# A change to a kernel

A Trainium2 kernel in raw Bass. Each change is traced through the code before it is run; then its result is given, and at the end why.

## The inputs

From the reference program:

~~~python
kernel_name = 'mk_gnn_ffn_d2_gnn_r16_0528b3'
~~~

The reference program's inputs, by name, type and shape:

~~~text
x: float32 [3125, 256]
src: int32 [50000]
dst: int32 [50000]
edge_type_16: int32 [50000]
edge_weight1: float32 [50000, 1]
L0_gnn_weight: float32 [16, 256, 256]
L0_ffn_gate_w: float32 [256, 16]
L0_ffn_gate_b: float32 [16]
L0_ffn_w1: float32 [16, 256, 512]
L0_ffn_w2: float32 [16, 256, 512]
L0_ffn_w3: float32 [16, 512, 256]
L1_gnn_W1: float32 [256, 256]
L1_gnn_a_src1: float32 [8, 32]
L1_gnn_a_dst1: float32 [8, 32]
L1_gnn_b1: float32 [256]
L1_gnn_W2: float32 [256, 256]
L1_gnn_a_src2: float32 [8, 32]
L1_gnn_a_dst2: float32 [8, 32]
L1_gnn_b2: float32 [256]
L1_ffn_sW1: float32 [256, 256]
L1_ffn_sb1: float32 [256]
L1_ffn_sW2: float32 [256, 128]
L1_ffn_sb2: float32 [128]
L1_ffn_sW3: float32 [128, 256]
L1_ffn_sb3: float32 [256]
L1_ffn_eW1: float32 [4, 256, 128]
L1_ffn_eb1: float32 [4, 128]
L1_ffn_eW2: float32 [4, 128, 64]
L1_ffn_eb2: float32 [4, 64]
L1_ffn_eW3: float32 [4, 64, 256]
L1_ffn_eb3: float32 [4, 256]
L1_ffn_gW: float32 [256, 4]
L1_ffn_gb: float32 [4]
~~~

## The kernel

This version passes the check below. Parts that the changes do not touch are left out, as marked.

~~~python
from contextlib import ExitStack
from itertools import islice
import concourse.bass as bass
from concourse import mybir
F32 = mybir.dt.float32
BF16 = mybir.dt.bfloat16
F32R = mybir.dt.float32r
I32 = mybir.dt.int32
U32 = mybir.dt.uint32
ALU = mybir.AluOpType
ACT = mybir.ActivationFunctionType
AX = mybir.AxisListType.X
P = 128
N = 3125
NT = 25
NP = NT * P
E = 50000
EW = 2 * P
ET = 196
S = 224
NS = NT + 1
SU = ET + NT
D = 256
R = 16
# ... lines 25 to 29 left out
HW = 33
MSG = 8 * HW
ROW = MSG + 8
HID = 512
MT = (2 * NP + R * (P - 1)) // P
GT = 5
NGR = NT // GT
NG = 8
LAG = 7
# ... lines 39 to 44 stand in the diff
        self.n = 0
    def put(self, ins):
        ins.then_inc(self.sem, 1)
        self.n += 1
        return self.n
# ... lines 50 to 57 left out
def build(nc, a, out):
    with ExitStack() as ctx:
        def sb(name, shape, dt=F32):
            return ctx.enter_context(nc.sbuf_tensor(name, shape, dt))
        def sem(name):
            return ctx.enter_context(nc.semaphore(name))
        def sems(name, n):
            return [sem(f"{name}{i}") for i in range(n)]
        def dram(name, shape, dt=F32):
            return nc.dram_tensor(name, shape, dt, kind="Internal").ap()
# ... lines 68 to 75 stand in the diff
        SE = {k: dram("se_" + k, [ET, EW], F32 if k == "nrm" else I32) for k in names}
        RD = dram("rd", [S, EW])
        DLD = dram("dld", [S, EW], BF16)
        REC = dram("rec", [E, 4], I32)
        X = sb("X", [P, NS, D])
        with nc.sbuf_tensor("XTr", [P, 2, NP], F32R) as XTr:
            pass
        XT = sb("XT", [P, 2, NP])
        ident = sb("ident", [P, P])
        iorow = sb("iorow", [P, P])
        iocol = sb("iocol", [P, 1])
# ... lines 87 to 89 left out
        ioi = sb("ioi", [P, P], I32)
        ioc = sb("ioc", [P, 1], I32)
        ios = sb("ios", [P, 4], I32)
        idx1T = sb("idx1T", [P, 512], I32)
        srcT = sb("srcT", [P, 512], I32)
# ... lines 95 to 97 left out
        doff = {m: sb(f"doff{m}", [1, S], I32) for m in (8, 48, D, MSG)}
# ... lines 99 to 102 left out
        ARENA = 34050
# ... lines 104 to 110 left out
        arena = sb("arena", [P, ARENA])
        top = [0]
        def take(n, dt=F32):
            v = arena[:, top[0]:top[0] + n]
            top[0] += n
            assert top[0] <= ARENA, top[0]
            return v if dt == F32 else v.bitcast(dt)
# ... lines 118 to 123 left out
        dv, ac, pl = Own(sem("own_dve")), Own(sem("own_act")), Own(sem("own_pool"))
# ... lines 125 to 133 left out
        d_x = sems("d_x", NGR)
        mv_ok, sq_ok, xn_ok, tp_ok, xt_ok = (sem(n) for n in ("mv_ok", "sq_ok", "xn_ok", "tp_ok", "xt_ok"))
        LN0, LN1, LN2, ELU, LN3 = (NT * k for k in range(5))
# ... lines 137 to 145 left out
        def dve_const():
            vec.memset(X[:, NT - 1:NS, :], 0.0).then_inc(k_ok, 1)
# ... lines 148 to 150 left out
            vec.tensor_copy(iorow[:, :], ioi[:, :]).then_inc(k_ok, 1)
            vec.tensor_copy(iorowb[:, :], ioi[:, :]).then_inc(k_ok, 1)
            vec.tensor_copy(iocol[:, :], ioc[:, :]).then_inc(k_ok, 1)
            vec.wait_ge(k_ok, CONST)
        def sp_x():
            for g in range(NGR):
                t0, t1 = g * GT, min(g * GT + GT, NT - 1)
                sync.dma_start(X[:, t0:t1, :], a["x"][t0 * P:t1 * P, :].rearrange("(t p) d -> p t d", p=P)).then_inc(d_x[g], 16)
            sync.wait_ge(k_ok, 1)
            sync.dma_start(X[0:N - (NT - 1) * P, NT - 1, :], a["x"][(NT - 1) * P:N, :]).then_inc(d_x[NGR - 1], 16)
        def dve_norm(L, before, keep=None, after=None):
            for g in range(NGR + 1):
# ... lines 163 to 174 left out
                vec.wait_ge(sq_ok, MV[L] // GT + g)
# ... lines 176 to 178 left out
                for i in range((g - 1) * GT, g * GT):
# ... lines 180 to 182 left out
                    vec.tensor_scalar(dst, X[:, i, :], mv[:, i, 0:1], rstd[:, i:i + 1], ALU.subtract,
                                      ALU.mult).then_inc(xn_ok, 1)
                if after:
                    after(g - 1)
        def pe_turn(L, i, src, ready):
            b = 5 + i % 3
            if ready:
                ten.wait_ge(xn_ok, ready)
# ... lines 191 to 208 left out
        def act_norm(L, then=None):
            for g in range(NGR + 1):
                if g < NGR:
                    act.wait_ge(mv_ok, MV[L] + (g + 1) * GT)
                    act.activation(rstd[:, g * GT:(g + 1) * GT], mv[:, g * GT:(g + 1) * GT, 1], ACT.Sqrt,
                                   bias=epsc[:, 0:1]).then_inc(sq_ok, 1)
                if g == 0:
                    continue
                for i in range((g - 1) * GT, g * GT):
                    act_turned(L, i)
                    if then and i > 1:
                        then(i - 2)
            if then:
                for i in (NT - 2, NT - 1):
                    then(i)
        def dve_norm0():
            dve_norm(LN0, lambda g: vec.wait_ge(d_x[g], 32 if g == NGR - 1 else 16))
        base0 = top[0]
# ... lines 227 to 246 left out
        top[0] = base1
# ... lines 248 to 266 left out
        d_w, d_tr = sems("d_w", 4), sems("d_tr", 2)
# ... lines 268 to 321 left out
        def pe_rows(i):
            c = i % 2
            ten.wait_ge(xl_ok, i + 1)
            for j in range(8):
# ... lines 326 to 338 left out
                for n, (x, k, w) in enumerate(terms):
                    mm = ten.matmul(B[b][:, :], x[c][:, k, :], w[:, k, 2 * j:2 * j + 2, :].rearrange("p r d -> p (r d)"),
# ... lines 341 to 356 left out
        def dve_rows(i):
            c = i % 2
            xs = XT[:, :, i * P:(i + 1) * P]
# ... lines 360 to 365 left out
        top[0] = base_sort
# ... lines 367 to 407 left out
        def dve_sort():
            own = Own(sem("sort_own"))
            def step(ins):
                vec.wait_ge(own.sem, own.put(ins))
# ... lines 412 to 417 left out
            for j in range(RL):
                vec.scalar_tensor_tensor(H[0:RW], V[0:RW], Kf[:, j:j + 1], H[0:RW], ALU.is_equal, ALU.add).then_inc(s_hi, 1)
# ... lines 420 to 441 left out
        def pe_tables(i):
# ... lines 443 to 455 left out
            elif i == 7:
                for n, (src, dst) in enumerate(tabs):
# ... lines 458 to 462 left out
                    for g in range(4):
                        mm = ten.transpose(B[b][:, g * P:(g + 1) * P], src[:, g // 2, g % 2 * P:(g % 2 + 1) * P], ident[:, :])
                    mm.then_inc(e_pe, 1)
        def dve_tables(i):
            def step(ins):
                vec.wait_ge(dv.sem, dv.put(ins))
# ... lines 469 to 471 left out
            elif i == 3:
# ... lines 473 to 480 left out
                for g in range(2):
                    vec.tensor_scalar(diag[:, g, :], ident[:, :], ff[:, g:g + 1], None, ALU.mult).then_inc(k_ok, 1)
            elif i == 4:
# ... lines 484 to 490 left out
                vec.tensor_scalar(df, df, float(NT), None, ALU.min).then_inc(k_ok, 1)
                vec.wait_ge(k_ok, SHIFT)
                dv.put(vec.tensor_scalar(d128, df, float(P), None, ALU.mult))
            elif i == 5:
# ... lines 495 to 503 left out
                vec.scalar_tensor_tensor(i1, rows["src"], float(R), rows["rel"], ALU.mult, ALU.add).then_inc(q_ok, 1)
# ... lines 505 to 511 left out
                vec.tensor_scalar(rr, ne[:, :, 0:EW], -BIG, None, ALU.mult).then_inc(q_ok, 1)
# ... lines 513 to 517 left out
        def pool_tables():
# ... lines 519 to 524 left out
            for k in names:
                for g in range(2):
                    m = P if g == 0 else S - P
                    pool.indirect_dma_start(rows[k][0:m, g, :], None, SE[k],
                                            bass.IndirectOffsetOnAxis(ap=ti[0:m, g:g + 1], axis=0)).then_inc(d_rw, 16)
# ... lines 530 to 560 left out
        top[0] = base0
        Gr = take(NG * 2 * D).rearrange("p (n a d) -> p n a d", n=NG, a=2)
        OHr = take(NG * 2 * P).rearrange("p (n a d) -> p n a d", n=NG, a=2)
        top[0] = max(top[0], 16384)
        zer = take(D)
        xf = X[:, :, :].rearrange("p t d -> p (t d)")
        xo = Offsets(vec, rv, D, (NS - 1) * D)
        d_g = sems("d_g", NG)
        d_zg, oh_r, gm_ok, ga_ok = (sem(n) for n in ("d_zg", "oh_r", "gm_ok", "ga_ok"))
        def pool_gather():
# ... lines 571 to 574 left out
            for s in range(SU):
                n = s % NG
                if s >= NG:
                    pool.wait_ge(gm_ok, (s - NG) // GS + 1)
                for h in range(2):
                    q = 2 * s + h
                    pool.indirect_dma_start(Gr[:, n, h, :], None, TR,
                                            bass.IndirectOffsetOnAxis(ap=idx1T[:, q:q + 1], axis=0)).then_inc(d_g[n], 16)
        def pe_gather():
            ten.wait_ge(ev_ok, 8 * NT)
            for s in range(SU):
                n = s % NG
                ten.wait_ge(d_g[n], 32 * (s // NG + 1))
                ten.wait_ge(oh_r, 2 * s + 2)
                if s >= NG:
                    ten.wait_ge(ga_ok, s - NG + 1)
                ten.matmul(B[n][:, 0:D], OHr[:, n, 0, :], Gr[:, n, 0, :], start=True, stop=False)
                mm = ten.matmul(B[n][:, 0:D], OHr[:, n, 1, :], Gr[:, n, 1, :], start=False, stop=True)
                if s % GS == GS - 1 or s == SU - 1:
                    mm.then_inc(gm_ok, 1)
        def dve_gather():
            vec.wait_ge(tm_ok, 8 * NT)
            vec.memset(zer, 0.0).then_inc(k_ok, 1)
            vec.wait_ge(tb_ok, 4)
            for s in range(SU + LAG):
                if s < SU:
                    n = s % NG
                    if s >= NG:
                        vec.wait_ge(gm_ok, (s - NG) // GS + 1)
                    for h in range(2):
                        q = 2 * s + h
                        vec.tensor_scalar(OHr[:, n, h, :], iorow[:, :], dlT[:, q:q + 1], nrmT[:, q:q + 1], ALU.is_equal,
                                          ALU.mult).then_inc(oh_r, 1)
                if s >= LAG:
# ... lines 609 to 612 left out
                        vec.wait_ge(ga_ok, q)
                    o = xf[:, bass.ds(xo.at(q), D)]
                    ins = vec.tensor_tensor(o, o, B[q % NG][:, 0:D], ALU.add)
                    ins.wait_op(gm_ok, q // GS + 1, "sem-ge")
# ... lines 617 to 626 stand in the diff
        bb2 = [take(D) for _ in range(2)]
        tad = take((NS + CH) * 8)
        raw_at = top[0]
        sW1 = take(2 * D).rearrange("p (k c) -> p k c", k=2)
# ... lines 631 to 636 left out
        raw_end = top[0]
        gB = take(4)
        sb1 = take(2)
        sb2 = take(1)
        eb1 = take(4)
        eb2 = take(2)
        B5 = take(D)
# ... lines 644 to 652 stand in the diff
        w3h, w3l = ([parts[:, n + (2 * i + c) * m:n + (2 * i + c + 1) * m].rearrange("p (k d) -> p k d", k=4)
# ... lines 654 to 659 stand in the diff
        gbb = take(R)
        lg, i8, i8f, tmp = by_tile(R), by_tile(8, U32), by_tile(8), by_tile(2)
# ... lines 662 to 684 stand in the diff
        tn_ok, tc_ok, w3h_ok, w3_ok, u1_ok, u2_ok, si_ok, hd_ok, hh_ok, hl_ok, dn_ok, yo_ok, cb_ok = (sem(n) for n in (
            "tn_ok", "tc_ok", "w3h_ok", "w3_ok", "u1_ok", "u2_ok", "si_ok", "hd_ok", "hh_ok", "hl_ok", "dn_ok", "yo_ok", "cb_ok"))
        D_FW = 18 * 16
        def flat(v):
            return v.rearrange("p t r -> p (t r)")
        def rows_of(v, n):
            return v.rearrange("p (o r) -> p o r", o=1).to_broadcast([P, n, R])
        def step(ins):
            vec.wait_ge(dv.sem, dv.put(ins))
        def dve_softmax(x, w, tmp, nth):
            n = x.shape[1]
            step(vec.tensor_reduce(tmp[:, :, 0], x, AX, ALU.max))
            vec.tensor_tensor(x, x, tmp[:, :, 0:1].to_broadcast([P, n, w]), ALU.subtract).then_inc(ex_in, 1)
# ... lines 698 to 700 left out
            step(vec.tensor_tensor(x, x, tmp[:, :, 1:2].to_broadcast([P, n, w]), ALU.mult))
        def act_exp(x, nth):
            act.wait_ge(ex_in, nth)
            act.activation(x, x, ACT.Exp).then_inc(ex_ok, 1)
        def dve_top2(x, m8, i8, i8f):
            for i in range(x.shape[1]):
                v = dv.put(vec.max(m8[:, i, :], x[:, i, :]))
# ... lines 708 to 712 left out
        def dve_route(b, t0, t1):
# ... lines 714 to 724 left out
            vec.tensor_tensor(both[:, t0:t1, :], oh2[0][:, t0:t1, :], oh2[1][:, t0:t1, :], ALU.add).then_inc(both_ok, 1)
# ... lines 726 to 731 left out
        def pe_rank(b, t0, t1):
            n = t1 - t0
            ten.wait_ge(ru_ok, 2)
            ten.wait_ge(both_ok, b + 1)
            ten.matmul(B[2 + b][:, 0:n * R], upper, flat(both[:, t0:t1, :]), start=True, stop=False)
            ten.wait_ge(seen_ok, t1)
            ten.matmul(B[2 + b][:, 0:n * R], ones, flat(seen[:, t0:t1, :]), start=False, stop=True).then_inc(rk_ok, 1)
        def dve_routing():
            vec.memset(ones, 1.0).then_inc(ru_ok, 1)
            vec.memset(seen[:, 0, :], 0.0).then_inc(seen_ok, 1)
            dve_norm(LN1, lambda g: None, keep=XN)
            vec.wait_ge(d_gw, 32)
            dve_route(0, 0, HALF)
            dve_route(1, HALF, NT)
            vec.wait_ge(rk_ok, 3)
            n = dv.put(vec.tensor_copy(cnt, B[4][:, 0:R]))
            cm3 = cmp_[:, 0:NT * R].rearrange("p (r t) -> p r t", r=R)
            step(vec.tensor_scalar(cm3, iorow[:, 0:NT].rearrange("p (o t) -> p o t", o=1).to_broadcast([P, R, NT]),
                                   float(P), None, ALU.mult))
            step(vec.tensor_tensor(cm3, cnt.rearrange("p (r o) -> p r o", o=1).to_broadcast([P, R, NT]), cm3, ALU.is_gt))
            step(vec.tensor_reduce(nt_, cm3, AX, ALU.add))
            step(vec.tensor_tensor_scan(ts_, ones[:, 0:R], nt_, 0.0, ALU.mult, ALU.add))
            step(vec.tensor_tensor(ts_, ts_, nt_, ALU.subtract))
            step(vec.scalar_tensor_tensor(place, rows_of(ts_, NT), float(P), place, ALU.mult, ALU.add))
# ... lines 756 to 762 stand in the diff
            step(vec.tensor_reduce(ej[0:1, 0:MT], cj[0:1], AX, ALU.add))
            n = dv.put(vec.tensor_scalar(ej[0:1, 0:MT], ej[0:1, 0:MT], -1.0, None, ALU.add))
# ... lines 765 to 773 stand in the diff
                for k in range(2):
                    for n in range(2):
                        step(vec.tensor_tensor(wtmp, wx[:, k, 0:D], avb[:, n, :], ALU.mult))
                        vec.tensor_reduce(wx[:, k, D + 8 * n:D + 8 * n + 8], wtmp.rearrange("p (h c) -> p h c", h=8), AX,
                                          ALU.add).then_inc(wx_ok, 1)
                        vec.wait_ge(wx_ok, 4 * layer + 2 * k + n + 1)
            dv.put(vec.memset(tad[:, NT * 8:], 0.0))
# ... lines 781 to 788 stand in the diff
                b = int(i >= HALF)
                n = i - b * HALF
                if i == 0:
                    ten.wait_ge(d_gw, 32)
                for k in range(2):
                    mm = ten.matmul(B[b][:, n * R:(n + 1) * R], XT[:, k, i * P:(i + 1) * P], gw[:, k, :], start=(k == 0),
                                    stop=(k == 1))
                mm.then_inc(lg_ok, 1)
            pe_norm(LN1, keep=XN, then=logits)
            pe_rank(0, 0, HALF)
# ... lines 799 to 820 stand in the diff
                sync.dma_start(bb2[layer], bias.rearrange("(o c) -> o c", o=1).to_broadcast([P, D])).then_inc(d_gp, 16)
                for n, v in enumerate((asrc, adst)):
                    sync.dma_start(avb2[layer][:, n, :],
                                   v.rearrange("h c -> (h c)").rearrange("(o c) -> o c", o=1)
                                   .to_broadcast([P, D])).then_inc(d_gp, 16)
# ... lines 826 to 833 left out
            once(gB, a["L1_ffn_gb"].rearrange("(o c) -> o c", o=1).to_broadcast([P, 4]))
# ... lines 835 to 839 left out
        def sp_last_rows():
            sync.wait_ge(wx_ok, 10)
            for h in range(2):
                sync.dma_start(eW2[:, :, h, 64 * h:64 * h + 64],
                               a["L1_ffn_eW2"].rearrange("(q h) p c -> h p q c", h=2)[h]).then_inc(d_fw, 16)
            sync.dma_start(B5[0:4, :], a["L1_ffn_eb3"]).then_inc(d_fw, 16)
            sync.dma_start(B5[4:5, :], a["L1_ffn_sb3"].rearrange("(o c) -> o c", o=1)).then_inc(d_fw, 16)
        rsp = [[sync.alloc_register(f"rs{k}_{i}") for i in range(16)] for k in range(2)]
        wv = [a[n].rearrange("e (k p) h -> p e k h", p=P) for n in ("L0_ffn_w1", "L0_ffn_w2", "L0_ffn_w3")]
        def sp_tile(j):
            b = j % NW
            if j % 16 == 0:
                sync.load(rsp[(j // 16) % 2], eji[0:1, j:j + 16])
            if j >= NW:
                sync.wait_ge(dn_ok, j - NW + 1)
# ... lines 855 to 878 stand in the diff
            if j > 1:
                ten.wait_ge(tc_ok, j - 1)
            ten.transpose(B[6 + c][:, 0:P], XGt[b][:, 0:P], ident[:, :])
            ten.transpose(B[6 + c][:, P:2 * P], XGt[b][:, P:2 * P], ident[:, :]).then_inc(tn_ok, 1)
        def pe_up(j):
            b, c = j % NW, j % 2
            ten.wait_ge(d_ew[b], 48 * (j // NW + 1))
            ten.wait_ge(tc_ok, j + 1)
            for bank, W, done, used in ((c, W1, u1_ok, si_ok), (2 + c, W2, u2_ok, hd_ok)):
                if j > 1:
                    ten.wait_ge(used, j - 1)
                for h in range(4):
                    for k in range(2):
                        mm = ten.matmul(B[bank][:, h * P:(h + 1) * P], W[b][:, k, h * P:(h + 1) * P], xTt[c][:, k, :],
                                        start=(k == 0), stop=(k == 1))
                mm.then_inc(done, 1)
        def pe_down(j):
# ... lines 896 to 898 left out
            if j > 1:
                ten.wait_ge(yo_ok, j - 1)
            terms = [(x, w, h) for x, w in ((hidh, w3h), (hidh, w3l), (hidl, w3h)) for h in range(4)]
            for n, (x, w, h) in enumerate(terms):
# ... lines 903 to 909 stand in the diff
                    pe_turn_rows(j + 1)
                pe_up(j)
                if j:
                    pe_down(j - 1)
            pe_down(MT - 1)
        def act_turned_rows(j):
            c = j % 2
            act.wait_ge(tn_ok, j + 1)
# ... lines 918 to 920 left out
        def act_up(j):
            b, c = j % NW, j % 2
            act.wait_ge(d_ew[b], 48 * (j // NW + 1))
# ... lines 924 to 926 left out
            act.wait_ge(u1_ok, j + 1)
            if j > 1:
                act.wait_ge(hd_ok, j - 1)
# ... lines 930 to 949 stand in the diff
            vec.tensor_tensor(w3l[c], W3[b], w3h[c].bitcast(F32), ALU.subtract).then_inc(w3_ok, 1)
            vec.wait_ge(u2_ok, j + 1)
            vec.wait_ge(si_ok, j + 1)
            vec.tensor_tensor(hid[c], sil[c], B[2 + c][:, :], ALU.mult).then_inc(hd_ok, 1)
            vec.wait_ge(hh_ok, j + 1)
            vec.tensor_tensor(hidl[c], hid[c], hidh[c].bitcast(F32), ALU.subtract).then_inc(hl_ok, 1)
        def dve_down(j):
            c = j % 2
            vec.wait_ge(dn_ok, j + 1)
            if j > 1:
                vec.wait_ge(d_yg[c], 16 * (j // 2))
            vec.tensor_copy(yst[c], B[4 + c][:, 0:D]).then_inc(yo_ok, 1)
        def dve_moe():
            for j in range(MT):
                dve_up(j)
# ... lines 965 to 985 stand in the diff
        AS, SC = xn[:, 0, 0:P], xn[0:8 * CH, 1, :]
        SM, EE, VV = (v.rearrange("p (s c) -> p s c", c=8) for v in (xn[:, 2, 0:P], xn[:, 3, 0:P], nrmT[:, 0:8 * CH]))
        EX = [nrmT[:, (1 + i) * P:(2 + i) * P].rearrange("p (s c) -> p s c", c=8) for i in range(2)]
        ACC = take(NS * MSG)
        acc3 = ACC.rearrange("p (n c) -> p n c", c=HW)
        NW_ = NS + CH
# ... lines 992 to 1000 left out
        O_AT = top[0]
        Gall = take(NG4 * CC * ROW)
        G = [Gall[:, i * CC * ROW:(i + 1) * CC * ROW].rearrange("p (s c) -> p s c", c=ROW) for i in range(NG4)]
        xtf = XT[:, :, :].rearrange("p k n -> p (k n)")
        OH = [xtf[:, i * CC * P:(i + 1) * CC * P].rearrange("p (s c) -> p s c", c=P) for i in range(2)]
        OT = [xtf[:, (4 + i) * CC * P // 2:(5 + i) * CC * P // 2].bitcast(BF16) for i in range(2)]
        hst = G[3].rearrange("p s c -> p (s c)")[:, 0:4 * ROW].rearrange("p (b c) -> p b c", b=4)
        SB = take(CC * 13, dt=BF16).rearrange("p (s c) -> p s c", c=26)
        OHb = [take(CC * P // 2, dt=BF16).rearrange("p (s c) -> p s c", c=P) for _ in range(2)]
        vp = take(CH)
        assert top[0] <= LATER, (top[0], LATER)
        O = [Gall[:, i * 5 * D:(i + 1) * 5 * D].rearrange("p (t c) -> p t c", c=D) for i in range(3)]
        O2 = [Gall[:, (3 + i) * 5 * D:(4 + i) * 5 * D].rearrange("p (t c) -> p t c", c=D) for i in range(3)]
        LOW = 4 * 2 * D + NT * 10
        mo_ = Offsets(vec, rm, 8, (NS - 1) * 8)
        ao_ = Offsets(vec, rv, MSG, (NS - 1) * MSG)
        tb_ = Offsets(vec, rt, 48, (NS - 1) * 48)
        to_ = Offsets(ten, rp, 48, (NS - 1) * 48)
        d_rep, d_ot, d_gat, d_ht = sems("d_rep", 2), sems("d_ot", 2), sems("d_gat", NG4), sems("d_ht", 4)
        pm_ok, p2_ok, pj_ok, one_ok = (sem(n) for n in ("pm_ok", "p2_ok", "pj_ok", "one_ok"))
# ... lines 1021 to 1030 left out
        def steps_of(c):
            return min(CH, SU - c * CH)
        def pe_project(L):
            def go(i):
# ... lines 1035 to 1039 left out
                for k in range(2):
                    mm = ten.matmul(B[b][:, 0:272], XT[:, k, i * P:(i + 1) * P], wx2[L][:, k, :], start=(k == 0), stop=(k == 1))
                mm.then_inc(pm_ok, 1)
            return go
        def act_project(L):
            def go(i):
# ... lines 1046 to 1054 left out
                act.copy(hst[:, b, MSG:ROW], B[b][:, D:D + 8]).then_inc(p2_ok, 1)
# ... lines 1056 to 1061 left out
        def pool_gat(L):
            for b in range(4):
                pool.wait_ge(d_ht[b], 16 * (L + 1) * (7, 6, 6, 6)[b])
            for c in range(NCH):
                for j in range(2 * steps_of(c)):
# ... lines 1067 to 1071 left out
                    pool.indirect_dma_start(G[c % NG4][:, j, :], None, HT[L],
                                            bass.IndirectOffsetOnAxis(ap=srcT[:, q:q + 1], axis=0)).then_inc(d_gat[c % NG4], 16)
        def sp_gat(L):
            for c in range(NCH):
# ... lines 1076 to 1078 left out
                sync.dma_start(rep[b], RD[c * CH:(c + 1) * CH, :].rearrange("s (o c) -> s o c", o=1)
                               .to_broadcast([CH, 8, EW])).then_inc(d_rep[b], 16)
                if c > 1:
                    sync.wait_ge(half_ok, turn(L, c - 3))
                sync.dma_start(OT[b], DLD[c * CH:(c + 1) * CH, :].rearrange("s c -> (s c)").rearrange("(o n) -> o n", o=1)
                               .to_broadcast([P, CC * P])).then_inc(d_ot[b], 16)
        def act_gat(L):
            def scores(c):
# ... lines 1087 to 1090 left out
                act.copy(AS.rearrange("p (a s h) -> p s a h", a=2, h=8),
                         G[c % NG4][:, :, MSG:ROW].rearrange("p (s a) h -> p s a h", a=2)).then_inc(as_ok, 1)
# ... lines 1093 to 1122 left out
        def pe_gat(L):
# ... lines 1124 to 1131 left out
            def expand(c):
# ... lines 1133 to 1137 left out
                for j in range(CC):
                    t = TB[:, bass.ds(to_.at(c * CH + j // 2), 48)]
                    mm = ten.matmul(B[4 + j // 8][:, 48 * (j % 8):48 * (j % 8) + 48], OT[b][:, j * P:(j + 1) * P], t,
                                    start=True, stop=True)
                return mm
            def maxima(c):
# ... lines 1144 to 1153 left out
                for j in range(CC):
                    n = 25 * (j // 2)
                    mm = ten.matmul(B[6][:, n:n + 25], OHb[b][:, j, :], SB[:, j, 0:25], start=(j % 2 == 0), stop=(j % 2 == 1))
                mm.then_inc(mx_ok, 1)
            def products(c, j0, j1):
                b, k = c % 2, L * NCH + c
                for j in range(j0, min(j1, steps_of(c))):
# ... lines 1161 to 1167 left out
                    mm = ten.matmul(B[n][:, 0:MSG], OH[b][:, 2 * j + 1, :], G[c % NG4][:, 2 * j + 1, 0:MSG], start=False,
# ... lines 1169 to 1187 left out
            def put(go, ready):
                ins = go()
                ins.wait_op(dv.sem, ready, "sem-ge")
                return ins
# ... lines 1192 to 1355 left out
        def dve_heads(g, done):
            t0 = g * GT
# ... lines 1358 to 1405 left out
        def pool_second_layer():
            for g in range(NGR):
                t0 = g * GT
# ... lines 1409 to 1414 left out
        top[0] = base0
# ... lines 1416 to 1424 left out
        top[0] = PARTS2_AT
# ... lines 1426 to 1472 left out
        def pool_last_norm():
            for g in range(NGR):
                t0 = g * GT
                pool.wait_ge(hd4_ok, g + 1)
                pool.tensor_tensor(X[:, t0:t0 + GT, :], X[:, t0:t0 + GT, :], O[g % 3], ALU.add).then_inc(at_ok, 1)
# ... lines 1478 to 1483 left out
        def act_last_norm():
            act.wait_ge(d_fw, D_FW)
            h = NRAW // 2
            for c in (slice(0, h), slice(h, NRAW)):
                act.copy(w_hi[:, c], arena[:, raw_at:raw_end][:, c]).then_inc(wh4_ok, 1)
            act.copy(B5h[0:8], B5[0:8, :]).then_inc(wh4_ok, 1)
            for g in range(NGR + 1):
                if g < NGR:
                    act.wait_ge(mv_ok, MV[LN3] + (g + 1) * GT)
# ... lines 1493 to 1499 left out
        def pe_last_norm():
            def logits(i):
                terms = [(x, k, w) for x, w in ((xhi3, 0), (xhi3, 1), (xlo3, 0)) for k in range(2)]
                for n, (x, k, w) in enumerate(terms):
                    mm = ten.matmul(B[0][:, i * 4:(i + 1) * 4], x[:, k, i * P:(i + 1) * P], gWp[w][:, k, :], start=(n == 0),
                                    stop=(n == 5))
                mm.then_inc(lg_ok, 1)
            for i in range(NT):
                ten.wait_ge(xn_ok, LN3 + i + 1)
# ... lines 1509 to 1541 left out
        def layer(tc, n):
            nn = width(tc)
            xs = slice(tc * 512, tc * 512 + nn)
# ... lines 1545 to 1557 left out
        def pe_unit(tc, n):
# ... lines 1559 to 1561 left out
            if n == ROWS:
                if tc == 0:
                    ten.wait_ge(wg_ok, 1)
                for i in range(nn // P):
                    mm = ten.transpose(unit_bank(m)[0:8, i * P:(i + 1) * P], wts[:, tc * 4 + i, :], ident[:, :])
                mm.then_inc(lm_ok, 1)
# ... lines 1568 to 1570 left out
            if n in PAIR:
                q = n - PAIR[0]
                ten.wait_ge(v_ok, UNITS * tc + ROWS + 1)
                for w, end in ((wTh, 0), (wTl, 1)):
                    mm = ten.matmul(B[(7, 0)[q]][:, 0:nn], sel[0:8, q].rearrange("p h c -> p (h c)"), w[tc % 2][0:8, 0:nn],
                                    start=(end == 0), stop=(end == 1))
                mm.then_inc(gb_ok, 1)
                ten.wait_ge(l_ok, lows(tc, EXPERT[2 * q + 1]))
            parts_, hi, lo, bias = layer(tc, n)
            for j, ((wh, wl), (xh, xl)) in enumerate(parts_):
                ten.matmul(unit_bank(m)[:, 0:nn], wh, xh, start=(j == 0), stop=False)
                ten.matmul(unit_bank(m)[:, 0:nn], wh, xl, start=False, stop=False)
                mm = ten.matmul(unit_bank(m)[:, 0:nn], wl, xh, start=False, stop=(j == 1))
            mm.then_inc(lm_ok, 1)
        def act_unit(tc, n):
# ... lines 1586 to 1594 left out
            parts_, hi, lo, bias = layer(tc, n)
            act.activation(hi, unit_bank(m)[:, 0:nn], ACT.Relu, bias=bias).then_inc(a_ok, 1)
# ... lines 1597 to 1618 left out
        def pool_unit(tc, n):
# ... lines 1620 to 1622 left out
            parts_, hi, lo, bias = layer(tc, n)
            pool.tensor_tensor(lo, rel[(lows(tc, n) - 1) % 4][:, 0:nn], hi.bitcast(F32), ALU.subtract).then_inc(l_ok, 1)
        A_UNITS, B_UNITS = FIRST + EXPERT + (ROWS,), (SHARED2,) + PAIR
        def pe_outputs(tc):
            ten.wait_ge(l_ok, lows(tc, PAIR[1]))
            for q in range(width(tc) // P):
# ... lines 1629 to 1635 left out
                for n, ((xh, xl), (wh, wl)) in enumerate(pairs):
                    ten.matmul(o, xh, wh, start=(n == 0), stop=False)
                    ten.matmul(o, xh, wl, start=False, stop=False)
                    mm = ten.matmul(o, xl, wh, start=False, stop=(n == 3))
                mm.then_inc(om_ok, 1)
        def dve_outputs(tc):
            for q in range(width(tc) // P):
                i = tc * 4 + q
                vec.wait_ge(om_ok, i + 1)
                vec.tensor_tensor(X[:, i, :], X[:, i, :], B[5 + i % 2][:, 0:D], ALU.add).then_inc(od_ok, 1)
# ... lines 1646 to 1655 left out
        def sp_outputs():
            for tc in range(NTC):
                n0, nn = tc * 512, width(tc)
                sync.wait_ge(od_ok, (n0 + nn) // P)
                if tc < NTC - 1:
                    sync.dma_start(out[n0:n0 + nn, :].rearrange("(t p) d -> p t d", p=P),
                                   X[:, tc * 4:tc * 4 + 4, :]).then_inc(d_out, 16)
                else:
                    sync.dma_start(out[n0:N, :], X[0:N - n0, NT - 1, :]).then_inc(d_out, 16)
# ... lines 1665 to 1667 left out
        def _(eng):
            sp_x()
            sp_weights()
            sp_transform()
            sp_gather()
# ... lines 1673 to 1678 stand in the diff
            sp_gat(0)
            sp_project(1)
            meet(sync, 4)
            sp_gat(1)
            sp_outputs()
        @block.gpsimd
        def _(eng):
            pool_const()
            pool_weights()
            pool_tables()
            pool_gather()
# ... lines 1690 to 1698 stand in the diff
            arrive(pool)
            meet(pool, 3)
            pool_second_layer()
            arrive(pool)
# ... lines 1703 to 1709 left out
        def _(eng):
            act.wait_ge(k_ok, CONST)
            act_norm(LN0)
# ... lines 1713 to 1720 left out
            act_norm(LN2, then=act_project(0))
# ... lines 1722 to 1736 left out
        def _(eng):
# ... lines 1738 to 1762 left out
        def _(eng):
# ... lines 1764 to 1809 left out
~~~

## The check

Each version is built for the chip and then run in the instruction-level simulator with its race detector on. The run must end, and the outputs must be finite and agree with the reference within bounds. A version can fail by a data race, a semaphore race, a deadlock, NaN or inf, wrong values, a read of memory that it has not written, or a refusal by the build. The simulator fills memory that was never written with NaN and refuses most reads of bytes that still belong to an earlier tile. The race detector takes semaphore waits and drains, with what follows from them, as order. Queue order serves between TensorE's matmuls and transposes, except in the row-tile case below; on another engine it does not order a compute instruction's write after an earlier compute instruction's read, whatever the distance. It also counts as data races, when nothing orders them, two engines on one PSUM bank and 32-partition quadrant, reads included; two matmuls from different row tiles of one tiling mode into one bank and quadrant; and two Pool instructions in which different Q7 cores both read or both write the same 16 partitions, the cores being counted from each operand's start partition. A wait on an engine's compute instruction covers its earlier compute instructions. Most reads of SBUF or PSUM bytes last written under another tensor's name are refused, padding included.

## Change 1, to the kernel above

~~~diff
--- before.py
+++ after.py
@@ -39,6 +39,8 @@
 GS = 4
 NW = 3
 HALF = 15
+KTH = 4096
+WHOLE = 12582912.0
 class Own:
     def __init__(self, sem):
         self.sem = sem
@@ -68,8 +70,8 @@
         vec, act, ten, pool, sync = nc.vector, nc.scalar, nc.tensor, nc.gpsimd, nc.sync
         PS = ctx.enter_context(nc.psum_tensor("banks", [P, 8, 512], F32))
         B = [PS[:, i, :] for i in range(8)]
-        XG = dram("xg", [MT * P, D])
-        YG = dram("yg", [MT * P, D])
+        XS = dram("xs", [1 + NP, D])
+        YS = dram("ys", [2 * KTH, D])
         TR = dram("tr", [NP * R, D])
         HT = [dram(f"ht{i}", [NP, ROW]) for i in range(2)]
         names = ("src", "dst", "rel", "nrm")
@@ -617,10 +619,7 @@
                     ins.then_inc(ga_ok, 1)
         def sp_gather():
             sync.wait_ge(k_ok, ZEROS)
-            for k in range(MT // 5):
-                sync.wait_ge(gm_ok, (13 * k + 12) // GS + 1)
-                sync.dma_start(XG[k * 5 * P:(k * 5 + 5) * P, :].rearrange("(t p) d -> p t d", p=P),
-                               zer.rearrange("p (o d) -> p o d", o=1).to_broadcast([P, 5, D])).then_inc(d_zg, 16)
+            sync.dma_start(XS[0:1, :], zer[0:1, :]).then_inc(d_zg, 16)
         LATER = ARENA - 5600
         top[0] = LATER
         wx2 = [take(2 * 272).rearrange("p (k c) -> p k c", k=2) for _ in range(2)]
@@ -644,9 +643,8 @@
         def by_tile(n, dt=F32, t=NT):
             return take(t * n, dt=dt).rearrange("p (t r) -> p t r", t=t)
         top[0] = base0
-        YB = [take(2 * D).rearrange("p (k d) -> p k d", k=2) for _ in range(4)]
+        cmp_ = take(MT * R)
         m8 = by_tile(8)
-        posi = take(2 * NT, dt=I32).rearrange("p (k t) -> p k t", k=2)
         avb2 = [take(2 * D).rearrange("p (s c) -> p s c", s=2) for _ in range(2)]
         wtmp = take(D)
         n, m = top[0], 2 * HID
@@ -654,6 +652,8 @@
                      for c in range(2)] for i in range(2))
         n += 4 * m
         hidh, hidl = ([parts[:, n + (2 * i + c) * HID:n + (2 * i + c + 1) * HID] for c in range(2)] for i in range(2))
+        YB = [arena[:, top[0] + i * 2 * GT * D:top[0] + (i + 1) * 2 * GT * D].rearrange("p (k t d) -> p k t d", k=2, t=GT)
+              for i in range(2)]
         XN = by_tile(D)
         assert n + 4 * HID <= top[0] <= PARTS
         gw = take(2 * R).rearrange("p (k r) -> p k r", k=2)
@@ -662,23 +662,30 @@
         oh2 = [by_tile(R) for _ in range(2)]
         both, seen, place = by_tile(R), by_tile(R, t=NT + 1), by_tile(R)
         cnt, nt_, ts_ = take(R), take(R), take(R)
-        cmp_ = arena[:, base0:base0 + MT * R]
         ej = take(MT)
         eji = take(MT + 15, dt=I32)
-        posf = take(2 * NT).rearrange("p (k t) -> p k t", k=2)
+        posf, row_, til_ = (take(2 * NT).rearrange("p (k t) -> p k t", k=2) for _ in range(3))
+        lo1, slot, half2 = take(1), take(MT), take(MT)
+        toi, fri = take(MT, dt=I32), take(MT, dt=I32)
         upper = take(P)
         ones = take(P)
         W1 = [take(2 * HID).rearrange("p (k h) -> p k h", k=2) for _ in range(NW)]
         W2 = [take(2 * HID).rearrange("p (k h) -> p k h", k=2) for _ in range(NW)]
         W3 = [take(4 * D).rearrange("p (k d) -> p k d", k=4) for _ in range(NW)]
+        ix_at = top[0] - 4 * D
         XGt = [take(D) for _ in range(NW)]
         xTt = [take(2 * P).rearrange("p (k c) -> p k c", k=2) for _ in range(2)]
         sil = [take(512) for _ in range(2)]
         hid = [take(512) for _ in range(2)]
         yst = [take(D) for _ in range(2)]
+        top[0] = max(top[0], ix_at + NT * P + NT * 2 * MT)
+        ohp = arena[:, ix_at:ix_at + NT * P].bitcast(BF16).rearrange("p (k t c) -> p k t c", k=2, t=NT)
+        ohj = arena[:, ix_at + NT * P:ix_at + NT * P + NT * 2 * MT].bitcast(BF16).rearrange("p (k t c) -> p k t c", k=2, t=NT)
         assert top[0] <= LATER, (top[0], LATER)
-        d_gw, d_sc, d_fw = sem("d_gw"), sem("d_sc"), sem("d_fw")
+        d_gw, d_xs, d_fw = sem("d_gw"), sem("d_xs"), sem("d_fw")
         d_gp = sem("d_gp")
+        ix_ok, id_ok, fr_ok = sem("ix_ok"), sem("id_ok"), sem("fr_ok")
+        d_cb = sems("d_cb", 2)
         lg_ok, ru_ok, ex_in, ex_ok, both_ok, rk_ok, seen_ok, ej_ok, wx_ok = (sem(n) for n in (
             "lg_ok", "ru_ok", "ex_in", "ex_ok", "both_ok", "rk_ok", "seen_ok", "ej_ok", "wx_ok"))
         d_ew, d_xg, d_yg = sems("d_ew", NW), sems("d_xg", NW), sems("d_yg", 2)
@@ -756,7 +763,6 @@
             for k in range(2):
                 step(vec.tensor_tensor(oh2[k], oh2[k], place, ALU.mult))
                 step(vec.tensor_reduce(posf[:, k, :], oh2[k], AX, ALU.add))
-            vec.tensor_copy(posi, posf).then_inc(ej_ok, 1)
             cj = cmp_.rearrange("p (j r) -> p j r", r=R)
             step(vec.tensor_tensor(cj[0:1], ts_[0:1].rearrange("p (o r) -> p o r", o=1).to_broadcast([1, MT, R]),
                                    iorow[0:1, 0:MT].rearrange("p (j o) -> p j o", o=1).to_broadcast([1, MT, R]), ALU.is_le))
@@ -765,9 +771,32 @@
             vec.memset(eji[0:1, MT:], 0).then_inc(ej_ok, 1)
             vec.wait_ge(dv.sem, n)
             vec.tensor_copy(eji[0:1, 0:MT], ej[0:1, 0:MT]).then_inc(ej_ok, 1)
+            step(vec.tensor_scalar(til_, posf, 1.0 / P, 0.5 / P - 0.5, ALU.mult, ALU.add))
+            step(vec.tensor_scalar(til_, til_, WHOLE, None, ALU.add))
+            step(vec.tensor_scalar(til_, til_, -WHOLE, None, ALU.add))
+            step(vec.scalar_tensor_tensor(row_, til_, -float(P), posf, ALU.mult, ALU.add))
+            step(vec.tensor_scalar(lo1, iocol[:, 0:1], 1.0, None, ALU.add))
+            for k in range(2):
+                vec.tensor_tensor(ohp[:, k], iorow.rearrange("p (o c) -> p o c", o=1).to_broadcast([P, NT, P]),
+                                  row_[:, k, :].rearrange("p (t o) -> p t o", o=1).to_broadcast([P, NT, P]),
+                                  ALU.is_equal).then_inc(ix_ok, 1)
+                hi, lo = ohj[:, k, :, 0:MT], ohj[:, k, :, MT:2 * MT]
+                step(vec.tensor_tensor(hi, iorow[:, 0:MT].rearrange("p (o c) -> p o c", o=1).to_broadcast([P, NT, MT]),
+                                       til_[:, k, :].rearrange("p (t o) -> p t o", o=1).to_broadcast([P, NT, MT]), ALU.is_equal))
+                n = dv.put(vec.tensor_scalar(lo, hi, lo1[:, 0:1], None, ALU.mult))
+                vec.wait_ge(dv.sem, n)
+                t0 = k * KTH // P
+                vec.tensor_tensor(hi, hi, iorow[:, t0:t0 + NT].rearrange("p (t o) -> p t o", o=1).to_broadcast([P, NT, MT]),
+                                  ALU.mult).then_inc(ix_ok, 1)
             step(vec.tensor_tensor(tmp[:, :, 0], m8[:, :, 0], m8[:, :, 1], ALU.add))
             step(vec.reciprocal(tmp[:, :, 1], tmp[:, :, 0]))
             step(vec.tensor_tensor(m8[:, :, 0:2], m8[:, :, 0:2], tmp[:, :, 1:2].to_broadcast([P, NT, 2]), ALU.mult))
+            vec.wait_ge(id_ok, 1)
+            step(vec.tensor_copy(half2, B[0][:, MT:2 * MT]))
+            step(vec.scalar_tensor_tensor(slot, B[0][:, 0:MT], float(P), half2, ALU.mult, ALU.add))
+            dv.put(vec.tensor_copy(toi, slot))
+            step(vec.tensor_scalar(half2, slot, float(KTH), -float(KTH), ALU.is_ge, ALU.mult))
+            vec.tensor_tensor(fri, slot, half2, ALU.add).then_inc(fr_ok, 1)
             vec.wait_ge(d_gp, 128)
             for layer in range(2):
                 wx, avb = wx2[layer], avb2[layer]
@@ -781,8 +810,7 @@
             vec.memset(B5[0:8, :], 0.0).then_inc(wx_ok, 1)
             vec.memset(eW2, 0.0).then_inc(wx_ok, 1)
         def act_routing():
-            act_norm(LN1)
-            act_exp(lg[:, 0:HALF, :], 1)
+            act_norm(LN1, then=lambda i: act_exp(lg[:, 0:HALF, :], 1) if i == HALF + 1 else None)
             act_exp(lg[:, HALF:NT, :], 2)
         def pe_routing():
             def logits(i):
@@ -799,22 +827,42 @@
             pe_rank(1, HALF, NT)
             ten.wait_ge(seen_ok, NT + 1)
             ten.matmul(B[4][:, 0:R], ones, seen[:, NT, :], start=True, stop=True).then_inc(rk_ok, 1)
+            for k in range(2):
+                ten.wait_ge(ix_ok, 2 * k + 2)
+                for i in range(NT):
+                    mm = ten.matmul(B[0][:, 0:2 * MT], ohp[:, k, i, :], ohj[:, k, i, :], start=(k == 0 and i == 0),
+                                    stop=(k == 1 and i == NT - 1))
+            mm.then_inc(id_ok, 1)
         def pool_routing():
             n = pl.put(pool.memset(upper, 1.0))
             pool.wait_ge(pl.sem, n)
             pool.affine_select(out=upper, in_=upper, compare_op=ALU.is_gt, fill=0.0, base=0, pattern=[[1, P]],
                                channel_multiplier=-1).then_inc(ru_ok, 1)
-            pool.wait_ge(ej_ok, 1)
-            pool.wait_ge(d_zg, 16 * (MT // 5))
-            for i in range(NT):
-                for k in range(2):
-                    pool.indirect_dma_start(XG, bass.IndirectOffsetOnAxis(ap=posi[:, k, i:i + 1], axis=0), XN[:, i, :],
-                                            None).then_inc(d_sc, 16)
+        def pool_moe():
+            def rows_of_tile(j):
+                pool.indirect_dma_start(XGt[j % NW], None, XS,
+                                        bass.IndirectOffsetOnAxis(ap=fri[:, j:j + 1], axis=0)).then_inc(d_xg[j % NW], 16)
+            pool.wait_ge(fr_ok, 1)
+            pool.wait_ge(d_xs, 16 * NGR)
+            pool.wait_ge(d_zg, 16)
+            for j in range(NW):
+                rows_of_tile(j)
+            for j in range(MT):
+                if j + NW < MT:
+                    pool.wait_ge(tn_ok, j + 1)
+                    rows_of_tile(j + NW)
+                pool.wait_ge(yo_ok, j + 1)
+                pool.indirect_dma_start(YS, bass.IndirectOffsetOnAxis(ap=toi[:, j:j + 1], axis=0), yst[j % 2],
+                                        None).then_inc(d_yg[j % 2], 16)
         def sp_routing():
             def once(view, src, **kw):
                 sync.dma_start(view, src, **kw).then_inc(d_fw, 16)
             sync.dma_start(gw, a["L0_ffn_gate_w"].rearrange("(k p) r -> p k r", p=P)).then_inc(d_gw, 16)
             sync.dma_start(gbb, a["L0_ffn_gate_b"].rearrange("(o r) -> o r", o=1).to_broadcast([P, R])).then_inc(d_gw, 16)
+            for g in range(NGR):
+                sync.wait_ge(xn_ok, LN1 + (g + 1) * GT)
+                sync.dma_start(XS[1 + g * GT * P:1 + (g + 1) * GT * P, :].rearrange("(t p) d -> p t d", p=P),
+                               XN[:, g * GT:(g + 1) * GT, :]).then_inc(d_xs, 16)
             for layer in range(2):
                 W, asrc, adst, bias = (a[f"L1_gnn_{n}{layer + 1}"] for n in ("W", "a_src", "a_dst", "b"))
                 sync.dma_start(wx2[layer][:, :, 0:D], W.rearrange("(k p) c -> p k c", p=P)).then_inc(d_gp, 16)
@@ -855,24 +903,24 @@
             for n, W in enumerate((W1, W2, W3)):
                 e = sync.snap(rsp[(j // 16) % 2][j % 16], min_val=0, max_val=R - 1)
                 sync.dma_start(W[b].rearrange("p (o k) h -> p o k h", o=1), wv[n][:, bass.ds(e, 1), :, :]).then_inc(d_ew[b], 16)
-        def sp_grouped(j):
-            b = j % NW
-            if j >= NW:
-                sync.wait_ge(tn_ok, j - NW + 1)
-            sync.dma_start(XGt[b], XG[j * P:(j + 1) * P, :]).then_inc(d_xg[b], 16)
         def sp_moe():
-            sync.wait_ge(ej_ok, 3)
+            sync.wait_ge(ej_ok, 2)
             for j in range(NW):
+                if j == NW - 1:
+                    sync.wait_ge(fr_ok, 1)
                 sp_tile(j)
-            sync.wait_ge(d_sc, 32 * NT)
-            for j in range(NW):
-                sp_grouped(j)
-            for j in range(MT):
-                if j + NW < MT:
-                    sp_grouped(j + NW)
-                if 2 <= j < MT - NW + 2:
-                    sp_tile(j - 2 + NW)
+            for j in range(NW, MT):
+                sp_tile(j)
             sp_last_rows()
+        def sp_combine():
+            sync.wait_ge(d_yg[0], 16 * 33)
+            sync.wait_ge(d_yg[1], 16 * 32)
+            for g in range(NGR):
+                if g > 1:
+                    sync.wait_ge(cb_ok, (g - 1) * GT)
+                for k in range(2):
+                    t0 = 1 + k * KTH + g * GT * P
+                    sync.dma_start(YB[g % 2][:, k], YS[t0:t0 + GT * P, :].rearrange("(t p) d -> p t d", p=P)).then_inc(d_cb[g % 2], 16)
         def pe_turn_rows(j):
             b, c = j % NW, j % 2
             ten.wait_ge(d_xg[b], 16 * (j // NW + 1))
@@ -903,7 +951,6 @@
                 mm = ten.matmul(B[4 + c][:, 0:D], x[c][:, h * P:(h + 1) * P], w[c][:, h, :], start=(n == 0), stop=(n == 11))
             mm.then_inc(dn_ok, 1)
         def pe_moe():
-            ten.wait_ge(ej_ok, 3)
             pe_turn_rows(0)
             for j in range(MT):
                 if j + 1 < MT:
@@ -930,20 +977,13 @@
             act.activation(sil[c], B[c][:, :], ACT.Silu).then_inc(si_ok, 1)
             act.wait_ge(hd_ok, j + 1)
             act.copy(hidh[c], hid[c]).then_inc(hh_ok, 1)
-        def act_out(j):
-            c = j % 2
-            act.wait_ge(yo_ok, j + 1)
-            act.dma_start(YG[j * P:(j + 1) * P, :], yst[c]).then_inc(d_yg[c], 16)
         def act_moe():
-            act.wait_ge(d_sc, 32 * NT)
+            act.wait_ge(d_xs, 16 * NGR)
             act_turned_rows(0)
             for j in range(MT):
                 if j + 1 < MT:
                     act_turned_rows(j + 1)
                 act_up(j)
-                if j:
-                    act_out(j - 1)
-            act_out(MT - 1)
         def dve_up(j):
             b, c = j % NW, j % 2
             vec.wait_ge(w3h_ok, j + 1)
@@ -965,21 +1005,12 @@
                 if j:
                     dve_down(j - 1)
             dve_down(MT - 1)
-        def pool_combine():
-            pool.wait_ge(d_yg[0], 16 * 33)
-            pool.wait_ge(d_yg[1], 16 * 32)
-            for i in range(NT):
-                if i > 3:
-                    pool.wait_ge(cb_ok, i - 3)
-                for k in range(2):
-                    pool.indirect_dma_start(YB[i % 4][:, k, :], None, YG,
-                                            bass.IndirectOffsetOnAxis(ap=posi[:, k, i:i + 1], axis=0)).then_inc(d_g[i % 4], 16)
         def dve_combine(g):
+            vec.wait_ge(d_cb[g % 2], 32 * (g // 2 + 1))
             for i in range(g * GT, g * GT + GT):
-                vec.wait_ge(d_g[i % 4], 32 * ((SU + NG - 4) // NG) + 32 * (i // 4 + 1))
-                step(vec.scalar_tensor_tensor(X[:, i, :], YB[i % 4][:, 0, :], m8[:, i, 0:1], X[:, i, :], ALU.mult, ALU.add))
-                vec.scalar_tensor_tensor(X[:, i, :], YB[i % 4][:, 1, :], m8[:, i, 1:2], X[:, i, :], ALU.mult,
-                                         ALU.add).then_inc(cb_ok, 1)
+                y = YB[g % 2][:, :, i % GT, :]
+                step(vec.scalar_tensor_tensor(X[:, i, :], y[:, 0], m8[:, i, 0:1], X[:, i, :], ALU.mult, ALU.add))
+                vec.scalar_tensor_tensor(X[:, i, :], y[:, 1], m8[:, i, 1:2], X[:, i, :], ALU.mult, ALU.add).then_inc(cb_ok, 1)
             vec.wait_ge(cb_ok, g * GT + GT)
         top[0] = base0
         rep = [idx1T[0:8 * CH, i * EW:(i + 1) * EW].bitcast(F32) for i in range(2)]
@@ -1673,6 +1704,7 @@
             meet(sync, 0)
             sp_routing()
             sp_moe()
+            sp_combine()
             sp_project(0)
             meet(sync, 2)
             sync.wait_ge(d_dl, 64)
@@ -1690,9 +1722,9 @@
             arrive(pool)
             meet(pool, 0)
             pool_routing()
+            pool_moe()
             arrive(pool)
             meet(pool, 1)
-            pool_combine()
             arrive(pool)
             meet(pool, 2)
             pool_gat(0)
~~~

### Trace

1. Hunks in order.
- Constants KTH=4096 and WHOLE are added.
- XG/YG become XS [3201,256] and YS [8192,256].
- sp_gather does one zero-row DMA into XS row 0.
- `cmp_` leads base0, YB moves onto XN's bytes, and posi goes.
- New takes: row_, til_, lo1, slot, half2, toi, fri. ohp/ohj start at ix_at, with sems d_xs, ix_ok, id_ok, fr_ok, d_cb.
- dve_routing builds one-hots, then toi/fri from B[0].
- act_exp 1 moves inside act_norm.
- pe_routing adds 50 matmuls into B[0].
- pool_routing is cut; pool_moe gathers XS rows and scatters into YS.
- sp_routing stores XN to XS; sp_moe is simplified; sp_combine is new.
- pe_moe drops its ej_ok wait; act_out goes; dve_combine waits on d_cb; the block lists change.

2. Index arithmetic. MT = (6400+2032)//128 = 65. For position 128t+r, til_ before rounding is t + r/128 - 0.496, within half of t, and the WHOLE add and subtract are separate fp32 writes, so it rounds to t; row_ = r. `hi` becomes 32k+t (at most 56) and `lo` is p+1 (at most 128), both exact in bf16. Slot = 4096k+128t+p+1: 1..3200 and 4097..7296, or 0 for an unused place. `fri` subtracts 4096 where slot is at least 4096, giving 1..3200, inside XS. The combine reads start at `1 + k * KTH + g * GT * P`, end at 7297, and match token order.

3. PSUM for the index product. Is B[0] free? It held logits 0..14, which dve_route(0) consumes before ix_ok is raised. Columns 0:130 fit a bank; start is set only at k=0, i=0, so k=1 accumulates. PE waits ix_ok 2, then 4; DVE increments run 1,2,3,4, and `lo` has its own dv wait before the second. DVE reads B[0] after id_ok. pe_up(0) overwrites B[0] only after d_xg, which follows fr_ok, after those reads. The removed `ten.wait_ge(ej_ok, 3)` is covered.

4. ohp/ohj space. ohp needs 6400 bf16 = 3200 words, ohj 6500 bf16 = 3250 words, matching the slices. They overlay W3[2], XGt and later buffers. sp_tile(2) is behind `sync.wait_ge(fr_ok, 1)`; XGt gathers are behind fr_ok in pool_moe; xTt is written after tn_ok, which follows d_xg. W1, W2, W3[0] and W3[1] lie below ix_at. The end is ix_at+6450, against LATER = 28450. Whether left-out lines take space before base0 is not shown, so the total cannot be formed.

5. Early exp. Could ACT at turned tile 18 (then(16)) block DVE? By then Sqrt for g=4 is issued, so dve_norm(LN1, keep=XN) can finish. PE needs ACT's turns for logits 0..14, and tiles 0..18 are turned. DVE raises ex_in 1, ACT resumes, and the PE norm ends before pe_rank(0). No cycle in the printed lines.

6. XN to XS. The stores wait xn_ok, LN1+5(g+1). XN shares bytes with w3h, w3l, hidh and hidl; ACT waits `act.wait_ge(d_xs, 16 * NGR)`, the full 80, before writing w3h, and DVE's w3l follows w3h_ok. Gathers wait d_xs 80 and d_zg 16. Every gathered row, row 0 included, is written.

7. pool_moe rings. Gathers 0..2 are issued. At j=0 tn_ok 1 frees XGt[0] for tile 3; at j=30 tn_ok 31 frees tile 33's slot; at j=61 tile 64 is issued. Each d_xg semaphore has one DMA in flight. yst: dve_down(2) waits d_yg[0] at 16, dve_down(64) waits 512 = 32 earlier scatters. Totals are 33 and 32, as sp_combine waits.

8. Scatter targets in YS. Do any scatters share rows? Every unused place has toi = 0, hence YS row 0. Used tiles number 50 plus the padding of 16 experts, around 58 for ordinary routing, so the tail tiles to 64 are wholly unused, and most experts' last tiles hold row-0 places. Scatters j and j+2 are ordered through d_yg[c], dve_down and yo_ok. For j=62 and 63: scatter 62 waits yo_ok 63, scatter 63 waits yo_ok 64. dve_down(63) waits d_yg[1] at 16*31, which covers scatter 61, not 62. So 62 and 63 may both be in flight, writing YS row 0. The Trainium skill, on DMA ordering, says two DMAs through one engine or queue are not ordered and only the completion semaphore orders them. Row 0 of YS is never read, so values are safe, but these are two writes to the same DRAM bytes with no order. The old scatter into XG had unique positions, and YG stores were disjoint, so this overlap is new.

9. Duplicates inside one scatter. The skill states that on repeated indices one writer's data lands. Row 0 is junk, so no value suffers.

10. YB's new place. It begins at base0+1040+200+1024+256 = base0+2520 and runs 5120 words over w3h, w3l and hidh. Its loads follow both full d_yg counts, thus PE's last pe_down. Group 2 waits cb_ok 5, group 4 waits 15; d_cb targets 32, 64, 96 hold. hst in G[3] lies beyond ACC's 6864 words and three further G buffers, clear of YB.

11. `LOW = 4 * 2 * D + NT * 10` = 2298 is exactly the old YB+m8+posi, the bytes once live until the combine. It is unchanged, while YB now lies above base0+2298 and inside ACC. If a left-out line clears ACC above LOW before the combine ends, that meets the YB loads. The lines using LOW are left out; this stays a risk in the same direction.

12. Remaining places. dve_combine uses two same-quadrant SBUF inputs, with `step` between its two updates. The `lo1` scalar is [P,1] fp32. `toi` is covered by fr_ok, a later DVE increment. sp_tile(j) keeps its dn_ok wait.

13. Weighing. Index math, rings and waits close. The open fault is step 8: adjacent scatters both write YS row 0 without order, on any input with two adjacent padded tiles. Step 11 would also appear as an unordered access. How the detector resolves indirect destinations is not printed, which leaves real room for a pass. The forecast is a data race, first at YS row 0.

Verdict before the run: it fails with a data race (chance of passing: 46 in 100).

### Result

The version failed with a data race.

~~~text
RaceCondition: Single-core race (core 0)
WRITE(ys) without proper synchronization with prior op WRITE(ys) that updates d_yg1 to 480, but this WRITE only waited on d_yg1 >= 464. Both are SDMA packets (numbered per (queue, engine) ring, over the whole run, in the order their producers registered them): prior is packets on SWDGE queue 0 (qPoolDynamic) engines 0,1,2,3,4,5,6,7,8,9,10,11,12,13,14,15 (#586 on engine 0); current is packets on SWDGE queue 0 (qPoolDynamic) engines 0,1,2,3,4,5,6,7,8,9,10,11,12,13,14,15 (#588 on engine 0): the two DMAs spray these bytes over their engines differently (or the simulator does not know which engine  [cut]
Prior Instruction I-5321 :  PL DMACopy out=[dt.float32@ys_set:[[256, 8192], [1, 256]]] in=[dt.float32@arena_set+25494:[[34050, 128], [1, 256]], dt.int32@arena_set+12367:[[34050, 128], [1, 1]], R[Pool_last_index_5319]] queue=qPoolDynamic mode=Copy oob_is_err=True cce_op=AluOpType.bypass single_packet=False ant_dge_precooked=False  update:S[d_yg1]+=16
Current Instruction I-5329 :  PL DMACopy out=[dt.float32@ys_set:[[256, 8192], [1, 256]]] in=[dt.float32@arena_set+25238:[[34050, 128], [1, 256]], dt.int32@arena_set+12368:[[34050, 128], [1, 1]], R[Pool_last_index_5327]] queue=qPoolDynamic mode=Copy oob_is_err=True cce_op=AluOpType.bypass single_packet=False ant_dge_precooked=False  update:S[d_yg0]+=16
~~~

## Trying a fix

Step 8 found this, taking tiles 62 and 63 as its example. The prior write, raising d_yg1 to 480, is scatter 59; the current one, on d_yg0, is scatter 60, whose d_yg1 bound of 464 covers only scatter 57. Each scatter needs its predecessor's full count.

~~~diff
--- before.py
+++ after.py
@@ -853,4 +853,6 @@
                     rows_of_tile(j + NW)
                 pool.wait_ge(yo_ok, j + 1)
+                if j:
+                    pool.wait_ge(d_yg[(j - 1) % 2], 16 * ((j + 1) // 2))
                 pool.indirect_dma_start(YS, bass.IndirectOffsetOnAxis(ap=toi[:, j:j + 1], axis=0), yst[j % 2],
                                         None).then_inc(d_yg[j % 2], 16)
~~~

Before scatter 60 the wait is d_yg[1] at 480, so scatter 59 has landed; by induction every earlier scatter has too. The awaited count comes only from DMAs already issued, so no cycle arises, and the next increment of that semaphore is issued after the wait. Repeats of row 0 inside one scatter remain, but that row is never read. The main risk is a hidden fault: YB now lies above the unchanged LOW, where left-out lines may clear ACC early. Chance of passing: 62 in 100.

The patched version failed with a data race.

~~~text
RaceCondition: Single-core race (core 0)
WRITE(arena) without proper synchronization with prior op WRITE(arena) that updates d_cb0 to 16, but this WRITE only waited on d_cb0 >= 0. The prior op is SDMA packets on HWDGE queue of SP (qSPDynamicHW) engines 0,1,2,3,4,5,6,7,8,9,10,11,12,13,14,15 (#301 on engine 0).
Prior Instruction I-1654 :  SP DMACopy wait:S[d_yg1]>=512 out=[dt.float32@arena_set+2520:[[34050, 128], [256, 5], [1, 256]]] in=[dt.float32@ys_set+256:[[256, 128], [32768, 5], [1, 256]]] queue=qSPDynamicHW mode=Copy oob_is_err=True cce_op=AluOpType.bypass single_packet=False ant_dge_precooked=True  update:S[d_cb0]+=16
Current Instruction I-37575 : DVE Memset out=[dt.float32@arena_set+2298:[[34050, 128], [1, 4566]]] mode=Const constant=0  update:S[own_dve]++1
~~~

### A second try, on top of the first

The scatter fault is gone; the risk of step 11 now shows. The first combine load fills `arena` from word 2520 on 2560 words and raises d_cb0 to 16. DVE's Memset clears 4566 words from 2298, up to 6864: exactly `ACC` above `LOW` = 2298, with base0 at 0. Its bound on d_cb0 is 0, so it is unordered with the load. The change moved YB from words 0 to 2048, below `LOW`, to 2520 to 7640. A repair must keep both YB buffers outside `ACC` while the early clear stays. The last 5120 words of the first three G buffers serve: their MoE users precede the full d_yg counts, gathers into them follow the combine through d_ht, and hst starts just above. Raising `LOW` past YB would leave no part of `ACC` for the early clear and touch left-out users.

~~~diff
--- before.py
+++ after.py
@@ -653,6 +653,4 @@
         n += 4 * m
         hidh, hidl = ([parts[:, n + (2 * i + c) * HID:n + (2 * i + c + 1) * HID] for c in range(2)] for i in range(2))
-        YB = [arena[:, top[0] + i * 2 * GT * D:top[0] + (i + 1) * 2 * GT * D].rearrange("p (k t d) -> p k t d", k=2, t=GT)
-              for i in range(2)]
         XN = by_tile(D)
         assert n + 4 * HID <= top[0] <= PARTS
@@ -1034,4 +1032,7 @@
         O_AT = top[0]
         Gall = take(NG4 * CC * ROW)
+        yb_at = 3 * CC * ROW - 4 * GT * D
+        YB = [Gall[:, yb_at + i * 2 * GT * D:yb_at + (i + 1) * 2 * GT * D].rearrange("p (k t d) -> p k t d", k=2, t=GT)
+              for i in range(2)]
         G = [Gall[:, i * CC * ROW:(i + 1) * CC * ROW].rearrange("p (s c) -> p s c", c=ROW) for i in range(NG4)]
         xtf = XT[:, :, :].rearrange("p k n -> p (k n)")
~~~

With CC at 16, three G buffers hold 13056 words, so YB takes 7936 to 13056 of Gall, above the whole of `ACC` and below hst. Those bytes were W1, W2 and perhaps W3, whose loads and readers end before scatter 64 completes. The cb_ok and d_cb counts and the space total stay. The remaining risk is a left-out early writer inside Gall, or another hidden fault after the combine; neither is indicated by the printed lines. Chance of passing: 80 in 100.

The patched version passed the check.

The pass confirms both repairs together; nothing was run on a chip. The wait removes every overlap between scatters, even of disjoint rows; repeats of row 0 inside one scatter remain. Moving YB cures the second fault and leaves the early clear alone.

Corrections:
- "covers only scatter 57": 464 counts the 29 odd scatters up to 57.
- "on 2560 words": the first load has 5·256 = 1280.
- "outside `ACC`": outside its cleared part would do.

"Those bytes were W1, W2 and perhaps W3" guesses at `O_AT`, whose takes are left out. The first message puts `toi[:, 59:60]` at word 12367, so W1 starts at word 12694, W2 at 15766 and W3 at 18838. If the left-out lines only take space after `ACC`, `O_AT` is at least 6864 and, by the assert on `LATER`, at most 8778. YB then covers parts of W2 and W3 for certain, and of W1 perhaps.

## Why change 1 failed

One rule decides the reported race, and a second fault stood behind it.

Writes of two DMAs to one row are not ordered by sharing an engine or queue; the ordering that the Trainium skill's DMA page gives a kernel author is the completion semaphore. Pool issues scatter j after `pool.wait_ge(yo_ok, j + 1)`, which reaches back to j - 2 through dve_down, never to j - 1. Distinct rows, not order, had protected the old scatters.

On a chip the order of the writes would be just as open, but the combine reads start at `t0 = 1 + k * KTH + g * GT * P`, so row 0 is never read. Only the checker objects.

That holds for the scatters. The second fault is a DVE clear and an SP load of the same words. The clear stands in left-out lines; its words and its missing wait on d_cb0 are read from the message. Both come after the MoE's use of these words, but nothing orders one against the other. DVE first waits for the load in dve_combine, after the clear, so a clear that lands after the load would turn expert outputs into zeros. `LOW` had protected the old buffers: it was the end of the bytes live until the combine, and the change moved YB without it.

The trace in hindsight. The forecast was right, and step 8 decided it. Its example pair, 62 and 63, has correct counts, but the message stops at an earlier pair, 59 and 60; its "around 58" used tiles was a guess.

Step 11 saw the second fault as a risk, and the first try's run bears it out: the clear comes before the combine. It is false in "inside ACC": YB spans base0+2520 to base0+7640, while ACC ends at base0+6864, so 776 words lie past it.

Step 13's doubt whether the detector sees such a clash is settled: it does.

To carry over. When a change sends unused entries of indirect scatters to one dump row, check whether consecutive scatters wait for each other's completion semaphore: alternating semaphores here order j against j+2 and later scatters, not against j+1, and a row that nobody reads is still a checked write. When it moves a buffer, check every constant that marks where the buffer used to end.
